# Routed expert tiles: gate and up projections produced already transposed from held weight copies, with rebalanced buffer counts

A Trainium2 kernel in Tile, reviewed for correctness before it was run.

## The reference

~~~python
import numpy as np
import jax
import jax.numpy as jnp
def _softmax(x, axis=-1):
    return jax.nn.softmax(x, axis=axis)
def _gelu(x):
    return jax.nn.gelu(x, approximate=True)
def _silu(x):
    return jax.nn.silu(x)
def _sigmoid(x):
    return jax.nn.sigmoid(x)
def _layernorm(x, axis=-1, eps=1e-05):
    m = jnp.mean(x, axis=axis, keepdims=True)
    v = jnp.var(x, axis=axis, keepdims=True)
    return (x - m) / jnp.sqrt(v + eps)
def _scatter_add(tgt, idx, src, axis=0):
    return tgt.at[idx].add(src)
def _segment_sum(src, seg, n):
    return jax.ops.segment_sum(src, seg, n)
kernel_name = 'mk_flamingo_gated_d1_seqx_r4_56dd21'
def setup_inputs(seed: int=0):
    np.random.seed(seed)
    _w = jnp.asarray
    def _rec_inputs():
        import jax
        import jax.numpy as jnp
        _rk = jax.random.key(seed)
        x = -0.0003929 + 0.9999 * jax.random.normal(jax.random.fold_in(_rk, 1), (4, 512, 256), jnp.float32)
        _lenS = 512 - jax.random.randint(jax.random.fold_in(_rk, 7), (4,), 0, max(1, 512 // 4) + 1, jnp.int32)
        _lenS2 = 1601 - jax.random.randint(jax.random.fold_in(_rk, 8), (4,), 0, max(1, 1601 // 4) + 1, jnp.int32)
        _ctx_768P = jax.random.normal(jax.random.fold_in(_rk, 11), (4, 16, 192), jnp.float32)
        _ctx_768c = jax.random.dirichlet(jax.random.fold_in(_rk, 511), 0.3 * jnp.ones((16,), jnp.float32), (4, 1601))
        _ctx_768t = jnp.einsum('bsk,bkd->bsd', _ctx_768c, _ctx_768P)
        _ctx_768t = _ctx_768t * jax.lax.rsqrt(jnp.mean(jnp.square(_ctx_768t)) + 1e-12) * 0.953939
        ctx_768 = -0.00055796 + 0.999787 * (_ctx_768t + 0.3 * jax.random.normal(jax.random.fold_in(_rk, 611), (4, 1601, 192), jnp.float32))
        _g = jax.random.normal(jax.random.fold_in(_rk, 9001), (2, 1), jnp.float32)
        _g = jnp.sign(_g) * jnp.maximum(jnp.abs(_g), 1.0) + (_g == 0) * 1.0
        g_xattn = _g[0]
        g_ffn = _g[1]
        return (x, ctx_768, g_xattn, g_ffn)
    x, ctx_768, g_xattn, g_ffn = _rec_inputs()
    def _L0_xattn_setup():
        import jax, jax.numpy as jnp
        import numpy as np
        IMAGE_DIM = 256
        TEXT_DIM = 192
        NUM_HEADS = 16
        HEAD_DIM = IMAGE_DIM // NUM_HEADS
        key = jax.random.key(seed)
        ks = jax.random.split(key, 14)
        B, N, M = (4, 1024, 128)
        s_img = 1.0 / np.sqrt(IMAGE_DIM)
        s_txt = 1.0 / np.sqrt(TEXT_DIM)
        s_ff = 1.0 / np.sqrt(2 * IMAGE_DIM)
        return {'x': jax.random.normal(ks[0], (B, N, IMAGE_DIM), jnp.float32), 'y': jax.random.normal(ks[1], (B, M, TEXT_DIM), jnp.float32), 'Wq': jax.random.normal(ks[2], (IMAGE_DIM, IMAGE_DIM), jnp.float32) * s_img, 'bq': jax.random.normal(ks[3], (IMAGE_DIM,), jnp.float32) * s_img, 'Wk': jax.random.normal(ks[4], (TEXT_DIM, IMAGE_DIM), jnp.float32) * s_txt, 'bk': jax.random.normal(ks[5], (IMAGE_DIM,), jnp.float32) * s_txt, 'Wv': jax.random.normal(ks[6], (TEXT_DIM, IMAGE_DIM), jnp.float32) * s_txt, 'bv': jax.random.normal(ks[7], (IMAGE_DIM,), jnp.float32) * s_txt, 'W1': jax.random.normal(ks[8], (IMAGE_DIM, 2 * IMAGE_DIM), jnp.float32) * s_img, 'b1': jax.random.normal(ks[9], (2 * IMAGE_DIM,), jnp.float32) * s_img, 'W2': jax.random.normal(ks[10], (2 * IMAGE_DIM, IMAGE_DIM), jnp.float32) * s_ff, 'b2': jax.random.normal(ks[11], (IMAGE_DIM,), jnp.float32) * s_ff}
    _L0_xattn_all = _L0_xattn_setup()
    _L0_xattn_in = {k: v for k, v in _L0_xattn_all.items() if k in ('Wq', 'bq', 'Wk', 'bk', 'Wv', 'bv', 'W1', 'b1', 'W2', 'b2')}
    del _L0_xattn_all
    def _L0_ffn_setup():
        import jax, jax.numpy as jnp
        import numpy as np
        B, S, H, I, E_ROUTED, TOP_K = (8, 512, 256, 512, 8, 2)
        def _expert(x, Wg, Wu, Wd):
            return jax.nn.silu(x @ Wg.T) * (x @ Wu.T) @ Wd.T
        key = jax.random.key(seed)
        ks = jax.random.split(key, 9)
        s = 0.02
        return {'x': jax.random.normal(ks[0], (B, S, H), dtype=jnp.float32), 'Wg_s': jax.random.normal(ks[1], (I, H), dtype=jnp.float32) * s, 'Wu_s': jax.random.normal(ks[2], (I, H), dtype=jnp.float32) * s, 'Wd_s': jax.random.normal(ks[3], (H, I), dtype=jnp.float32) * s, 'Wg': jax.random.normal(ks[4], (E_ROUTED, I, H), dtype=jnp.float32) * s, 'Wu': jax.random.normal(ks[5], (E_ROUTED, I, H), dtype=jnp.float32) * s, 'Wd': jax.random.normal(ks[6], (E_ROUTED, H, I), dtype=jnp.float32) * s, 'Wr': jax.random.normal(ks[7], (E_ROUTED, H), dtype=jnp.float32) * s, 'rb': jnp.zeros((E_ROUTED,), dtype=jnp.float32)}
    _L0_ffn_all = _L0_ffn_setup()
    _L0_ffn_in = {k: v for k, v in _L0_ffn_all.items() if k in ('Wg_s', 'Wu_s', 'Wd_s', 'Wg', 'Wu', 'Wd', 'Wr', 'rb')}
    del _L0_ffn_all
    return {'x': x, 'ctx_768': ctx_768, 'g_xattn': g_xattn, 'g_ffn': g_ffn, 'L0_xattn_Wq': _L0_xattn_in['Wq'], 'L0_xattn_bq': _L0_xattn_in['bq'], 'L0_xattn_Wk': _L0_xattn_in['Wk'], 'L0_xattn_bk': _L0_xattn_in['bk'], 'L0_xattn_Wv': _L0_xattn_in['Wv'], 'L0_xattn_bv': _L0_xattn_in['bv'], 'L0_xattn_W1': _L0_xattn_in['W1'], 'L0_xattn_b1': _L0_xattn_in['b1'], 'L0_xattn_W2': _L0_xattn_in['W2'], 'L0_xattn_b2': _L0_xattn_in['b2'], 'L0_ffn_Wg_s': _L0_ffn_in['Wg_s'], 'L0_ffn_Wu_s': _L0_ffn_in['Wu_s'], 'L0_ffn_Wd_s': _L0_ffn_in['Wd_s'], 'L0_ffn_Wg': _L0_ffn_in['Wg'], 'L0_ffn_Wu': _L0_ffn_in['Wu'], 'L0_ffn_Wd': _L0_ffn_in['Wd'], 'L0_ffn_Wr': _L0_ffn_in['Wr'], 'L0_ffn_rb': _L0_ffn_in['rb']}
def reference(x, ctx_768, g_xattn, g_ffn, L0_xattn_Wq, L0_xattn_bq, L0_xattn_Wk, L0_xattn_bk, L0_xattn_Wv, L0_xattn_bv, L0_xattn_W1, L0_xattn_b1, L0_xattn_W2, L0_xattn_b2, L0_ffn_Wg_s, L0_ffn_Wu_s, L0_ffn_Wd_s, L0_ffn_Wg, L0_ffn_Wu, L0_ffn_Wd, L0_ffn_Wr, L0_ffn_rb):
    import jax
    import jax.numpy as jnp
    def _L0_xattn_ref(x, y, Wq, bq, Wk, bk, Wv, bv, W1, b1, W2, b2):
        import jax, jax.numpy as jnp
        import numpy as np
        IMAGE_DIM = 256
        TEXT_DIM = 192
        NUM_HEADS = 16
        HEAD_DIM = IMAGE_DIM // NUM_HEADS
        B, N, _ = x.shape
        M = y.shape[1]
        q = (x @ Wq + bq).reshape(B, N, NUM_HEADS, HEAD_DIM)
        k = (y @ Wk + bk).reshape(B, M, NUM_HEADS, HEAD_DIM)
        v = (y @ Wv + bv).reshape(B, M, NUM_HEADS, HEAD_DIM)
        scale = 1.0 / np.sqrt(HEAD_DIM)
        scores = jnp.einsum('bnhd,bmhd->bhnm', q, k) * scale
        attn = jax.nn.softmax(scores, axis=-1)
        out = jnp.einsum('bhnm,bmhd->bnhd', attn, v).reshape(B, N, IMAGE_DIM)
        h = jax.nn.relu(out @ W1 + b1)
        return h @ W2 + b2
    def _L0_ffn_ref(x, Wg_s, Wu_s, Wd_s, Wg, Wu, Wd, Wr, rb):
        import jax, jax.numpy as jnp
        import numpy as np
        B, S, H, I, E_ROUTED, TOP_K = (8, 512, 256, 512, 8, 2)
        def _expert(x, Wg, Wu, Wd):
            return jax.nn.silu(x @ Wg.T) * (x @ Wu.T) @ Wd.T
        shared = _expert(x, Wg_s, Wu_s, Wd_s)
        logits = jnp.einsum('bsh,eh->bse', x, Wr) + rb
        probs = jax.nn.sigmoid(logits)
        scores, idx = jax.lax.top_k(probs, TOP_K)
        cw = (jax.nn.one_hot(idx, E_ROUTED, dtype=x.dtype) * scores[..., None]).sum(-2)
        out = shared
        for e in range(E_ROUTED):
            out = out + cw[..., e:e + 1] * _expert(x, Wg[e], Wu[e], Wd[e])
        return out
    x = x + jnp.tanh(g_xattn[0]) * _L0_xattn_ref(_layernorm(x, axis=-1), ctx_768, L0_xattn_Wq, L0_xattn_bq, L0_xattn_Wk, L0_xattn_bk, L0_xattn_Wv, L0_xattn_bv, L0_xattn_W1, L0_xattn_b1, L0_xattn_W2, L0_xattn_b2)
    x = x + jnp.tanh(g_ffn[0]) * _L0_ffn_ref(_layernorm(x, axis=-1), L0_ffn_Wg_s, L0_ffn_Wu_s, L0_ffn_Wd_s, L0_ffn_Wg, L0_ffn_Wu, L0_ffn_Wd, L0_ffn_Wr, L0_ffn_rb)
    return x
_drawn_inputs = setup_inputs
def setup_inputs(seed=0):
    import zlib
    import numpy as np
    out = dict(_drawn_inputs(seed))
    spreads = {'L0_ffn_rb': (0.0, 0.8)}
    factors = {'L0_xattn_bq': 8.0,
     'L0_xattn_bk': 64.0,
     'L0_ffn_Wg': 3.174,
     'L0_ffn_Wu': 3.135,
     'L0_ffn_Wd': 3.135,
     'L0_ffn_Wr': 3.669,
     'L0_ffn_Wg_s': 3.177,
     'L0_ffn_Wu_s': 2.908,
     'L0_ffn_Wd_s': 2.914}
    for name, (base, spread) in spreads.items():
        noise = np.random.default_rng([zlib.crc32(name.encode()), seed]).standard_normal(out[name].shape)
        drawn = base * np.exp(spread * noise) if base else spread * noise
        out[name] = jnp.asarray(drawn.astype(out[name].dtype))
    for name, factor in factors.items():
        out[name] = (out[name] * factor).astype(out[name].dtype)
    return out
~~~

## The kernel before

This version passed the check below.

Parts that the change does not touch are left out, as marked.

~~~python
import itertools
from contextlib import ExitStack
import concourse.bass as bass
import concourse.tile as tile
from concourse import mybir
from concourse.masks import make_identity, make_upper_triangular
from concourse._compat import with_exitstack
FP = mybir.dt.float32
AF = mybir.ActivationFunctionType
ALU = mybir.AluOpType
AX = mybir.AxisListType
PSUM = bass.MemoryType.PSUM
P = 128
EPS = 1e-5
HD = 16
HS = 32
HPG = P // HS
TOP = 2
I32 = mybir.dt.int32
U32 = mybir.dt.uint32
BF = mybir.dt.bfloat16
@with_exitstack
def kernel_body(
    ctx: ExitStack,
    tc: tile.TileContext,
    x: bass.AP,
    ctxT: bass.AP,
    gates: bass.AP,
    wq: bass.AP,
    bq: bass.AP,
    wk: bass.AP,
    bk: bass.AP,
    wv: bass.AP,
    bv: bass.AP,
    w1: bass.AP,
    b1: bass.AP,
    w2: bass.AP,
    b2: bass.AP,
    wgT: bass.AP,
    wuT: bass.AP,
    wdT: bass.AP,
    wrT: bass.AP,
    rb: bass.AP,
    sel: bass.AP,
    order: bass.AP,
    out: bass.AP,
):
    nc = tc.nc
    B, D, M = ctxT.shape
    NT, H = x.shape
    S = NT // B
    NTB = S // P
    G = wq.shape[1] // P
    NG = B * G
    NH = G * HPG
    KC = D // 2
    NKT = -(-M // P)
    NCH = 4
    CH = -(-M // NCH)
    chunks = [(c * CH, min(CH, M - c * CH)) for c in range(NCH)]
    NW = M // S
    assert S == NTB * P and NW * S < M and M - NW * S <= P and NTB * NW + 1 == NKT
    ktiles = [(t * P, min(P, M - t * P)) for t in range(NKT)]
    NE = wgT.shape[0]
    NR = NE - 1
    I = wgT.shape[2]
    NI = I // P
    NF = w1.shape[1] // P
    SCALE = 1.0 / HD**0.5
    const = ctx.enter_context(tc.tile_pool(name="const", bufs=1))
    resid = ctx.enter_context(tc.tile_pool(name="resid", bufs=1))
    ident = const.tile([P, P], FP, name="ident")
    make_identity(nc, ident)
    xs = []
    for b in range(B):
        xb = resid.tile([P, NTB, H], FP, name=f"xb{b}")
# ... lines 77 to 81 left out
    x2T = resid.tile([P, 2, NT], FP, name="x2T")
    TILES = (TOP * NT + NR * (P - 1)) // P
    rows_x = tc.dram_tile([NT, H], FP, name="rows_x")
    rows_y = tc.dram_tile([TOP * NT, H], FP, name="rows_y")
    lgt = resid.tile([P, NT // P, NR], FP, name="lgt")
# ... lines 87 to 97 left out
    gt = const.tile([P, 2], FP, name="gt")
    bq_t = const.tile([P, G], FP, name="bq_t")
    b1_t = const.tile([P, NF], FP, name="b1_t")
    rb_t = const.tile([P, NR], FP, name="rb_t")
    ord_t = const.tile([P, NR], FP, name="ord_t")
    wr_t = const.tile([P, 2, NR], FP, name="wr_t")
    w_sh = resid.tile([P, 6, I], FP, name="w_sh")
    last = ExitStack()
    p2 = last.enter_context(tc.tile_pool(name="p2", bufs=2))
    p1 = last.enter_context(tc.tile_pool(name="p1", bufs=1))
    w1_t = p1.tile([P, 2, NF * P], FP, name="w1_t")
    w2_t = p1.tile([P, NF, H], FP, name="w2_t")
    b2_t = p1.tile([P, H], FP, name="b2_t")
    xattn = ExitStack()
    sp2 = xattn.enter_context(tc.tile_pool(name="sp2", bufs=2, side="right"))
    sp1 = xattn.enter_context(tc.tile_pool(name="sp1", bufs=1, side="right"))
    esp = xattn.enter_context(tc.tile_pool(name="esp", bufs=10, side="right"))
    wq_t = sp1.tile([P, 2, G * P], FP, name="wq_t")
    wq_d = sp1.tile([P, 2, NH * HD], FP, name="wq_d")
    bq_d = sp1.tile([P, 2], FP, name="bq_d")
    wk_t = sp1.tile([KC + 1, 2, NH * HD], FP, name="wk_t")
    wv_t = sp1.tile([KC + 1, 2, G * P], FP, name="wv_t")
    ps_ms = ctx.enter_context(tc.tile_pool(name="ps_ms", bufs=1, space=PSUM))
    ps_av = ctx.enter_context(tc.tile_pool(name="ps_av", bufs=1, space=PSUM))
    ps_sc = xattn.enter_context(tc.tile_pool(name="ps_sc", bufs=3, space=PSUM))
    ps_mx = xattn.enter_context(tc.tile_pool(name="ps_mx", bufs=3, space=PSUM))
    ctx_t = sp1.tile([KC + 1, 2, M], FP, name="ctx_t")
    nc.vector.memset(ctx_t[KC : KC + 1, 1, :], 1.0)
    ks = [sp1.tile([P, M], FP, name=f"ks_{n}") for n in range(3)]
    qs = [sp1.tile([P, S], FP, name=f"qs_{n}") for n in range(2)]
    vs = [sp1.tile([P, NH, HS], FP, name=f"vs_{n}") for n in range(NKT + 2)]
    neg = sp1.tile([P, NTB, HPG, HS], FP, name="neg")
# ... lines 130 to 132 left out
    for n, t in enumerate(vs):
        engine = nc.gpsimd if n % 2 else nc.vector
        engine.memset(t[:, :, HD:], 1.0)
    def load_ctx(b, parts=((0, M),)):
        for o, n in parts:
# ... lines 138 to 141 left out
    wk_slots = p1.tile([P, NF, S], FP, tag="hid", name="wk_slots")[: KC + 1, :2, :]
# ... lines 143 to 177 left out
    tg = const.tile([P, 2], FP, name="tg")
    def ln_stats(mv, t, src):
        st = p2.tile([P, 6], FP, tag="bnst")
        nc.vector.bn_stats(st, src)
        nc.vector.bn_aggr(mv[:, t, :], st)
    mv1 = const.tile([P, NT // P, 2], FP, name="mv1")
    rstd1 = const.tile([P, NT // P], FP, name="rstd1")
    mv2 = const.tile([P, NT // P, 2], FP, name="mv2")
    rstd2 = const.tile([P, NT // P], FP, name="rstd2")
    xnT, qT, qA, mxs = {}, {}, {}, {}
    qd, kd, hid, oR, oS, oT, toks, ys = {}, {}, {}, {}, {}, {}, {}, {}
    def side():
        return ps_ms.tile([P, S], FP, tag="ms", name="ms")
# ... lines 191 to 194 left out
    def rstd_of(b, mv, rstd, engine):
        var = p2.tile([P, NTB], FP, tag="var")
        nc.vector.tensor_scalar(var, mv[:, rows(b), 1], EPS, None, ALU.add)
        first = p2.tile([P, NTB], I32, tag="first")
        nc.vector.tensor_scalar(first, var.bitcast(I32), 1, None, ALU.arith_shift_right)
        nc.vector.tensor_scalar(first, first, -1.0, float(0x5F3759DF), ALU.mult, ALU.add)
        y = first.bitcast(FP)
        engine.tensor_scalar(var, var, -0.5, None, ALU.mult)
        for n in range(3):
            sq = p2.tile([P, NTB], FP, tag="sq")
            engine.tensor_tensor(sq, y, y, ALU.mult)
            engine.tensor_tensor(sq, sq, var, ALU.mult)
            to = rstd[:, rows(b)]
            if engine is nc.vector:
                engine.scalar_tensor_tensor(to, sq, 1.5, y, ALU.add, ALU.mult)
            else:
                engine.tensor_scalar(sq, sq, 1.5, None, ALU.add)
                engine.tensor_tensor(to, y, sq, ALU.mult)
            y = to
    xn = {}
    def apply(b, mv, rstd, engine):
        xn[b] = p2.tile([P, NTB, H], FP, tag="xn", name=f"xn_{b}")
        for t in range(NTB):
            tt = b * NTB + t
            engine.tensor_scalar(
                xn[b][:, t, :],
                xs[b][:, t, :],
                mv[:, tt, 0:1],
                rstd[:, tt : tt + 1],
                ALU.subtract,
                ALU.mult,
            )
    def turned(b, c, dst, ps):
        ps = side() if ps is None else ps
        for t in range(NTB):
            nc.tensor.transpose(
                ps[:, t * P : (t + 1) * P], xn[b][:, t, c * P : (c + 1) * P], ident
            )
        nc.scalar.copy(dst, ps)
    def make_xnT(b, c, ps=None):
        if c == 0:
            xnT[b] = sp1.tile([P, 2, S], FP, tag="xnT", name=f"xnT_{b}")
# ... lines 237 to 239 left out
    def home_of(i):
        qT[i] = qs[i % 2]
        mxs[i] = sp2.tile([P, NTB, HPG, NCH], FP, tag="mxs", name=f"mxs_{i}")
    def first_q(i, ps=None):
        home_of(i)
        ps = side() if ps is None else ps
        for c in range(2):
            nc.tensor.matmul(
                ps,
                lhsT=wq_t[:, c, i * P : (i + 1) * P],
# ... lines 250 to 254 left out
    def make_q(b, h2, h):
        ps = side()
        n = half_of(h)
        for c in range(2):
            nc.tensor.matmul(
                ps[:, n],
                lhsT=wq_d[:, c, h2 * P : (h2 + 1) * P],
# ... lines 262 to 265 left out
        if not h:
            qd[b, h2] = sp1.tile([P, S], FP, tag="qd", name=f"qd_{b}_{h2}")
# ... lines 268 to 278 left out
    def make_k(b, h2, part, ps=None):
        if part == 0:
            kd[b, h2] = sp1.tile([P, M], FP, tag="kd", bufs=2, name=f"kd_{b}_{h2}")
        o, n = chunks[part]
        ps = side() if ps is None else ps
        for c in range(2):
            r = slice(0, KC + c)
            nc.tensor.matmul(
                ps[:, :n],
                lhsT=wk_t[r, c, h2 * P : (h2 + 1) * P],
# ... lines 289 to 291 left out
            )
        nc.scalar.copy(kd[b, h2][:, o : o + n], ps[:, :n])
    def spread(i, queues=(nc.sync,)):
        b, g = divmod(i, G)
# ... lines 296 to 302 left out
    def make_v(b, kt):
# ... lines 304 to 306 left out
        for c in range(2):
            r = slice(0, KC + c)
            nc.tensor.matmul(
                ps[:n, : NH * HD],
                lhsT=ctx_t[r, c, o : o + n],
# ... lines 312 to 314 left out
            )
        nc.scalar.copy(
            v_of(b, kt)[:n, :, :HD],
            ps[:n, : NH * HD].rearrange("p (h d) -> p h d", d=HD),
# ... lines 319 to 321 left out
    REST = M - NW * S
    def maximum(i, u, j, ps, n=0):
        last = u == NTB * NW
        qb, c = (n, NW) if last else divmod(u, NW)
        nc.tensor.matmul(
            ps[:, n * REST : (n + 1) * REST] if last else ps,
            lhsT=qT[i][slot_of(j), qb * P : (qb + 1) * P],
# ... lines 329 to 343 left out
    def run(burst):
        made = []
        for first, then, at, j, pool, tag in burst:
            made.append(pool.tile([P, S], FP, tag=tag, name=tag))
            first(*at, j, made[-1])
        for n in range(1, NTB):
            for (first, then, at, j, pool, tag), ps in zip(burst, made):
                if first is maximum and at[1] == NTB * NW:
                    first(*at, j, ps, n)
        return [lambda b=b, ps=ps: b[1](*b[2], b[3], ps) for b, ps in zip(burst, made)]
    def negate(i):
# ... lines 355 to 362 left out
    def turn_neg(i):
        negT[i] = side()
        for t in range(NTB):
            nc.tensor.transpose(
                negT[i][:, t * P : (t + 1) * P],
                neg[:, t].rearrange("p j d -> p (j d)"),
                ident,
            )
    def qA_add(i):
        qA[i] = sp2.tile([P, S], FP, tag="qA", name=f"qA_{i}")
        nc.vector.tensor_tensor(qA[i], qT[i], negT[i], ALU.add)
    def score(i, kt, j, ps):
        o, n = ktiles[kt]
        r = slot_of(j)
        nc.tensor.matmul(
            ps[:n, :], lhsT=ks[i % 3][r, o : o + n], rhs=qA[i][r, :], start=True, stop=True
        )
    es, avs = {}, {}
    def exponent(i, kt, j, ps):
        n = ktiles[kt][1]
        es[(i * NKT + kt) % 2, j] = esp.tile([P, S], FP, tag="es", name="es")
        nc.scalar.activation(es[(i * NKT + kt) % 2, j][:n], ps[:n], AF.Exp, scale=SCALE)
    av = {}
    def add_values(i, kt, h=None):
        b, g = divmod(i, G)
        if kt == 0:
            av[i] = ps_av.tile([P, S], FP, tag="av", name=f"av_{i}")
        n = ktiles[kt][1]
        cols = half_of(h)
        for j in range(HPG):
            nc.tensor.matmul(
                av[i][j * HS : (j + 1) * HS, cols],
                lhsT=v_of(b, kt)[:n, g * HPG + j, :],
                rhs=es[(i * NKT + kt) % 2, j][:n, cols],
# ... lines 397 to 399 left out
        if kt == NKT - 1 and h != 0:
            avs[i] = p2.tile([P, S], FP, tag="avs", name=f"avs_{i}")
            nc.vector.tensor_copy(avs[i], av[i])
    def collect(i):
        b, g = divmod(i, G)
        if g % 2 == 0:
            oR[b] = p1.tile([P, S], FP, tag="oR", name=f"oR_{i}")
            oS[b] = p1.tile([P, S], FP, tag="oS", name=f"oS_{i}")
# ... lines 408 to 412 left out
    LOTS = 8
    def divide(b, h2, t):
        if h2 == t == 0:
            oT[b] = p1.tile([P, 2, S], FP, tag="oT", name=f"oT_{b}")
        n = slice(t * S // LOTS, (t + 1) * S // LOTS)
        nc.vector.reciprocal(oS[b][:, n], oS[b][:, n])
        nc.vector.tensor_tensor(oT[b][:, h2, n], oR[b][:, n], oS[b][:, n], ALU.mult)
    def normalize(i):
        b, g = divmod(i, G)
        if g == 2:
            toks[b] = p1.tile([P, NTB, P], FP, tag="oS", name=f"toks_{b}")
        ps = side()
        for t in range(NTB):
            nc.tensor.transpose(
                ps[:, t * P : (t + 1) * P], avs[i][:, t * P : (t + 1) * P], ident
            )
        heads = ps.rearrange("p (t j d) -> p t j d", j=HPG, d=HS)
        rec = p2.tile([P, NTB, HPG, 1], FP, tag="rec")
# ... lines 431 to 434 left out
        nc.vector.tensor_tensor(
# ... lines 436 to 439 left out
            rec.to_broadcast([P, NTB, HPG, HD]),
            ALU.mult,
        )
    def make_oT(b):
        ps = side()
        for t in range(NTB):
            nc.tensor.transpose(ps[:, t * P : (t + 1) * P], toks[b][:, t, :], ident)
        nc.scalar.copy(oT[b][:, 1, :], ps)
    def mlp_in(b, f, h=None):
        if f == 0 and not h:
            hid[b] = p1.tile([P, NF, S], FP, tag="hid", name=f"hid_{b}")
        ps = side()
        n = half_of(h)
        for c in range(2):
            nc.tensor.matmul(
                ps[:, n],
                lhsT=w1_t[:, c, f * P : (f + 1) * P],
# ... lines 457 to 461 left out
    def mlp_out(b, t, h=None):
        ps = side()
        n = slice(0, H) if h is None else slice(h * H // 2, (h + 1) * H // 2)
        for f in range(NF):
            nc.tensor.matmul(
                ps[:, n],
                lhsT=hid[b][:, f, t * P : (t + 1) * P],
# ... lines 469 to 472 left out
        if not h:
            ys[b, t] = p2.tile([P, H], FP, tag="y", name=f"y_{b}_{t}")
        nc.vector.tensor_tensor(ys[b, t][:, n], ps[:, n], b2_t[:, n], ALU.add)
    def residual(b, t):
        xt = xs[b][:, t, :]
        nc.vector.scalar_tensor_tensor(xt, ys[b, t], tg[:, 0:1], xt, ALU.mult, ALU.add)
        ln_stats(mv2, b * NTB + t, xt)
    def route(b, part):
# ... lines 481 to 488 left out
        ts = range(NTB // 2 * (part - 2), NTB // 2 * (part - 1))
        ps = side().rearrange("p (t e) -> p t e", t=NTB)[:, : len(ts), :NR]
        for n, t in enumerate(ts):
            tt = b * NTB + t
            for c in range(2):
                nc.tensor.matmul(
                    ps[:, n, :],
                    lhsT=x2T[:, c, tt * P : (tt + 1) * P],
# ... lines 497 to 500 left out
        nc.vector.tensor_tensor(
            lgt[:, b * NTB + ts[0] : b * NTB + ts[-1] + 1, :],
            ps,
            rb_t.unsqueeze(1).to_broadcast([P, len(ts), NR]),
            ALU.add,
        )
    LAST = NG * NKT - 1
    late = {s: [] for s in range(-2, LAST + 1)}
    large = set()
    def put(where, i, kt, work, *args):
        if where is late and work not in (spread, spread_q, collect, divide, load_ctx, load_expert, stats1, rstd_of, apply, residual):
            large.add(i * NKT + kt)
        where[i * NKT + kt].append(lambda: work(*args))
    def put_all(i, kts, pieces):
        for kt, piece in zip(kts, pieces, strict=True):
# ... lines 516 to 562 left out
    def step(s):
# ... lines 564 to 590 left out
        if halves:
            add_values(*divmod(s, NKT), 1)
        for work in late[s]:
            work()
    with tc.manual_schedule(
        engines={
# ... lines 597 to 601 left out
    ):
        first_loads()
        for c in range(2):
            r = slice(0, KC + c)
            nc.scalar.copy(
                wk_t[r, c, :].rearrange("p (h d) -> p h d", d=HD),
                wk_slots[r, c, :].rearrange("p (h d) -> p h d", d=HS)[:, :, :HD],
# ... lines 609 to 613 left out
        for part in range(NCH):
            pool, tag = (ps_mx, "mx") if part == NCH - 1 else (ps_sc, "sc")
            make_k(0, 0, part, ps=pool.tile([P, S], FP, tag=tag, name="k0"))
        spread(0, (nc.sync, nc.scalar, nc.sync, nc.sync))
        make_k(0, 1, 0)
        for c in range(2):
            make_xnT(0, c, ps_mx.tile([P, S], FP, tag="mx", name="xnT0"))
        first_q(0, ps_sc.tile([P, S], FP, tag="sc", name="q0"))
        spread(1)
        for u in range(NKT):
# ... lines 624 to 632 left out
            if u == NCH:
                spread(2)
                other_loads()
                nc.scalar.activation(tg, gt, AF.Tanh)
                for c in range(2):
                    nc.scalar.copy(
                        wq_d[:, c, :].rearrange("p (h d) -> p h d", d=HD),
                        wq_t[:, c, :].rearrange("p (h d) -> p h d", d=HS)[:, :, :HD],
                    )
        for s in range(-2, LAST + 1):
            step(s)
    xattn.close()
    w_pool = ctx.enter_context(tc.tile_pool(name="w_pool", bufs=1, side="right"))
    up_pool = ctx.enter_context(tc.tile_pool(name="up_pool", bufs=2, side="right"))
    ps_g = ctx.enter_context(tc.tile_pool(name="ps_g", bufs=2, space=PSUM))
    ps_u = ctx.enter_context(tc.tile_pool(name="ps_u", bufs=2, space=PSUM))
    ps_o = ctx.enter_context(tc.tile_pool(name="ps_o", bufs=2, space=PSUM))
    w_all = w_pool.tile([P, NR, 6, I], FP, name="w_all")
    for e in range(NR):
        load_expert(e + 1, w_all[:, e])
    wd_sh = w_sh[:, 4:6, :].rearrange("p c (k h) -> p (c k) h", h=H)
    def shared_pieces(b):
        hT, gp = {}, {}
        def half(f, ps, off):
            for c in range(2):
                nc.tensor.matmul(
                    ps,
                    lhsT=w_sh[:, off + c, f * P : (f + 1) * P],
                    rhs=x2T[:, c, b * S : (b + 1) * S],
                    start=(c == 0),
                    stop=(c == 1),
                )
        def gate(f):
            gp[f] = ps_g.tile([P, S], FP, tag="g", name="gp")
            half(f, gp[f], 0)
        def up(f):
            ps = ps_u.tile([P, S], FP, tag="u", name="up")
            half(f, ps, 2)
            sg = up_pool.tile([P, S], FP, tag="sg")
            nc.scalar.activation(sg, gp[f], AF.Silu)
            hT[f] = up_pool.tile([P, S], FP, tag="hT", name=f"hT_{b}_{f}", bufs=6)
            nc.vector.tensor_tensor(hT[f], sg, ps, ALU.mult)
        def down(t):
            op = ps_o.tile([P, H], FP, tag="o", name="op")
            for f in range(NI):
                nc.tensor.matmul(
                    op,
                    lhsT=hT[f][:, t * P : (t + 1) * P],
                    rhs=wd_sh[:, f, :],
                    start=(f == 0),
                    stop=(f == NI - 1),
                )
            xt = xs[b][:, t, :]
            nc.vector.scalar_tensor_tensor(xt, op, tg[:, 1:2], xt, ALU.mult, ALU.add)
        for f in range(NI):
            yield lambda: gate(f)
            yield lambda: up(f)
        for t in range(NTB):
            yield lambda: down(t)
    shared = (piece for b in range(B) for piece in shared_pieces(b))
    def fill(n):
        for _ in range(n):
            next(shared)()
    with tc.manual_schedule(engines={mybir.EngineType.PE}):
        normalize(NG - 1)
        fill(1)
        make_oT(B - 1)
        fill(1)
        for f in range(NF):
            fill(1)
            mlp_in(B - 1, f)
        for t in range(NTB):
            fill(1)
            mlp_out(B - 1, t)
            residual(B - 1, t)
        rstd_of(B - 1, mv2, rstd2, nc.vector)
        apply(B - 1, mv2, rstd2, nc.vector)
        fill(2)
        for part in range(4):
            if part < 3:
                fill(1)
            route(B - 1, part)
    last.close()
    moe = ctx.enter_context(tc.tile_pool(name="moe", bufs=1, reuse_waits="tile"))
    work = ctx.enter_context(tc.tile_pool(name="work", bufs=2, reuse_waits="tile"))
    NTT = NT // P
    NJ = TOP * NTT
    shp = [P, NTT, NR]
    triu = moe.tile([P, P], FP, name="triu")
    make_upper_triangular(nc, triu, 1.0, diag=False)
    ones = moe.tile([P, P], FP, name="ones")
    nc.gpsimd.memset(ones, 1.0)
    steps_i = moe.tile([P, P], I32, name="steps_i")
    nc.gpsimd.iota(steps_i, pattern=[[1, P]], base=0, channel_multiplier=0)
    steps = moe.tile([P, P], FP, name="steps")
    nc.vector.tensor_copy(steps, steps_i)
    pair_i = moe.tile([P, NJ, 2], I32, name="pair_i")
    nc.gpsimd.iota(pair_i[:, :, 0], pattern=[[1, NJ]], base=-NJ, channel_multiplier=0)
    nc.gpsimd.iota(pair_i[:, :, 1], pattern=[[0, NJ]], base=0, channel_multiplier=1)
    pair = moe.tile([P, NJ, 2], BF, name="pair")
    nc.vector.tensor_copy(pair, pair_i)
    xg = [moe.tile([P, H], FP, name=f"xg_{n}") for n in range(4)]
    for t in xg:
        nc.gpsimd.memset(t, 0.0)
    prob = moe.tile(shp, FP, name="prob")
    picks = [moe.tile(shp, FP, name=f"pick{k}") for k in range(TOP)]
    cws = [moe.tile([P, NTT], FP, name=f"cw{k}") for k in range(TOP)]
    tile_e = moe.tile([1, TILES], I32, name="tile_e")
    tiles_used = moe.tile([1, 1], I32, name="tiles_used")
    place = moe.tile([P, NJ], FP, name="place")
    at_tile = moe.tile([P, NJ], FP, name="at_tile")
    at_row = moe.tile([P, NJ], FP, name="at_row")
    dest = moe.tile([P, TILES], U32, name="dest")
    token = moe.tile([P, TILES], U32, name="token")
    hits = moe.tile(shp, FP, name="hits")
    both = moe.tile(shp, FP, name="both")
    def choose():
        ordb = ord_t.unsqueeze(1).to_broadcast(shp)
        nc.scalar.activation(prob, lgt, AF.Sigmoid)
        left = moe.tile(shp, FP, name="left")
        top = moe.tile([P, NTT, 1], FP, name="top")
        top2 = top.rearrange("p t o -> p (t o)")
        def first_best(dst, src):
            nc.vector.tensor_reduce(top2, src, AX.X, ALU.max)
            nc.vector.tensor_tensor(hits, src, top.to_broadcast(shp), ALU.is_equal)
            nc.vector.tensor_tensor(hits, hits, ordb, ALU.mult)
            nc.vector.tensor_reduce(top2, hits, AX.X, ALU.max)
            nc.vector.tensor_tensor(dst, ordb, top.to_broadcast(shp), ALU.is_equal)
        first_best(picks[0], prob)
        nc.vector.scalar_tensor_tensor(left, picks[0], -2.0, prob, ALU.mult, ALU.add)
        first_best(picks[1], left)
        nc.vector.tensor_tensor(both, picks[0], picks[1], ALU.add)
    def find_places():
        flat = both.rearrange("p t e -> p (t e)")
        before = ps_ms.tile([P, S], FP, tag="ms", name="before")[:, : NTT * NR]
        nc.tensor.matmul(before, lhsT=triu, rhs=flat, start=True, stop=True)
        total = ps_av.tile([P, S], FP, tag="av", name="total")[:, : NTT * NR]
        nc.tensor.matmul(total, lhsT=ones, rhs=flat, start=True, stop=True)
        tot = moe.tile(shp, FP, name="tot")
        nc.vector.tensor_copy(tot.rearrange("p t e -> p (t e)"), total)
        acc = [moe.tile(shp, FP, name=f"acc{k}") for k in range(2)]
# ... lines 774 to 781 left out
        count = src[:, NTT - 1, :]
        wide = [P, NR, NTT]
        full = moe.tile(wide, FP, name="full")
        marks = moe.tile([P, NTT], FP, name="marks")
        nc.vector.tensor_scalar(marks, steps[:, :NTT], float(P), None, ALU.mult)
        nc.vector.tensor_tensor(
            full,
# ... lines 789 to 792 left out
        used = moe.tile([P, NR], FP, name="used")
        nc.vector.tensor_reduce(used, full, AX.X, ALU.add)
        ends = [moe.tile([P, NR], FP, name=f"ends{k}") for k in range(2)]
        end, d, k = used, 1, 0
        while d < NR:
            dst = ends[k]
            nc.vector.tensor_copy(dst[:, :d], end[:, :d])
            nc.vector.tensor_tensor(dst[:, d:], end[:, d:], end[:, : NR - d], ALU.add)
            end, d, k = dst, 2 * d, 1 - k
        base = moe.tile([P, NR], FP, name="base")
        nc.vector.tensor_tensor(base, end, used, ALU.subtract)
        nc.vector.tensor_scalar(base, base, float(P), None, ALU.mult)
        row = moe.tile(shp, FP, name="row")
        nc.vector.tensor_tensor(row, src, tot, ALU.subtract)
        nc.vector.tensor_tensor(
            row, row, before.rearrange("p (t e) -> p t e", e=NR), ALU.add
        )
        nc.vector.tensor_tensor(
            row, row, base.unsqueeze(1).to_broadcast(shp), ALU.add
        )
        for k in range(TOP):
            nc.vector.tensor_tensor(hits, picks[k], row, ALU.mult)
            nc.vector.tensor_reduce(
                place[:, k * NTT : (k + 1) * NTT], hits, AX.X, ALU.add
            )
        nc.vector.tensor_scalar(
            at_tile, place, 1.0 / P, -(P - 1) / (2.0 * P), ALU.mult, ALU.add
        )
        nc.vector.tensor_scalar(at_tile, at_tile, 1.5 * 2.0**23, None, ALU.add)
        nc.vector.tensor_scalar(at_tile, at_tile, -1.5 * 2.0**23, None, ALU.add)
        nc.vector.scalar_tensor_tensor(
            at_row, at_tile, -float(P), place, ALU.mult, ALU.add
        )
        owner = [1, TILES, NR]
        past = moe.tile(owner, FP, name="past")
        nc.vector.tensor_tensor(
            past,
            end[0:1].unsqueeze(1).to_broadcast(owner),
            steps[0:1, :TILES].unsqueeze(2).to_broadcast(owner),
            ALU.is_le,
        )
        te = moe.tile([1, TILES], FP, name="te")
        nc.vector.tensor_reduce(te, past, AX.X, ALU.add)
        nc.vector.tensor_scalar(tile_e, te, float(NR - 1), None, ALU.min)
        nc.vector.tensor_copy(tiles_used, end[0:1, NR - 1 : NR])
    PART = 8
    whose = {}
    def invert(part):
        js = slice(part * PART, (part + 1) * PART)
        if part == 0:
            whose[0] = ps_av.tile([P, S], FP, tag="av", name="whose")[:, : 2 * TILES]
        rows_of = [P, PART, P]
        tiles_of = [P, PART, TILES]
        both_of = [P, PART, 2, TILES]
        in_row = work.tile(rows_of, BF, tag="in_row", bufs=3, name="in_row")
        nc.vector.tensor_tensor(
            in_row,
            at_row[:, js].unsqueeze(2).to_broadcast(rows_of),
            steps.unsqueeze(1).to_broadcast(rows_of),
            ALU.is_equal,
        )
        in_tile = work.tile(tiles_of, BF, tag="in_tile", name="in_tile")
        nc.vector.tensor_tensor(
            in_tile,
            at_tile[:, js].unsqueeze(2).to_broadcast(tiles_of),
            steps[:, :TILES].unsqueeze(1).to_broadcast(tiles_of),
            ALU.is_equal,
        )
        values = work.tile(both_of, BF, tag="values", name="values")
        nc.vector.tensor_tensor(
            values,
            in_tile.unsqueeze(2).to_broadcast(both_of),
            pair[:, js].unsqueeze(3).to_broadcast(both_of),
            ALU.mult,
        )
        for j in range(PART):
            at = part * PART + j
            nc.tensor.matmul(
                whose[0],
                lhsT=in_row[:, j, :],
                rhs=values[:, j].rearrange("p k t -> p (k t)"),
                start=(at == 0),
                stop=(at == NJ - 1),
            )
    def addresses():
        d = moe.tile([P, TILES], FP, name="dest_f")
        nc.vector.tensor_scalar(d, whose[0][:, :TILES], float(P), float(NJ * P), ALU.mult, ALU.add)
        nc.vector.tensor_tensor(d, d, whose[0][:, TILES:], ALU.add)
        nc.vector.tensor_copy(dest, d)
        second = moe.tile([P, TILES], FP, name="second")
        nc.vector.tensor_scalar(second, d, float(NT), None, ALU.is_ge)
        nc.vector.scalar_tensor_tensor(d, second, -float(NT), d, ALU.mult, ALU.add)
        nc.vector.tensor_copy(token, d)
    def weights():
        for k in range(TOP):
            nc.vector.tensor_tensor(hits, picks[k], prob, ALU.mult)
            nc.vector.tensor_reduce(cws[k], hits, AX.X, ALU.add)
            nc.vector.tensor_scalar(cws[k], cws[k], tg[:, 1:2], None, ALU.mult)
    w_flat = w_all.rearrange("p e c i -> p (e c i)")
    owners = {}
    xT = {}
    hid2 = {}
    hT2 = {}
    def fetch(i):
        if i < TILES:
            nc.gpsimd.indirect_dma_start(
                out=xg[i % 4],
                out_offset=None,
                in_=rows_x,
                in_offset=bass.IndirectOffsetOnAxis(ap=token[:, i : i + 1], axis=0),
                bounds_check=NT - 1,
                oob_is_err=False,
            )
    def take(i):
        ps = ps_ms.tile([P, S], FP, tag="ms", name="tx")[:, :H].rearrange(
            "p (c n) -> p c n", n=P
        )
        for c in range(2):
            nc.tensor.transpose(ps[:, c, :], xg[i % 4][:, c * P : (c + 1) * P], ident)
        xT[i] = work.tile([P, 2, P], FP, tag="xT", name=f"xT_{i}")
        nc.scalar.copy(xT[i], ps)
    def half(i, ps, off):
        for c in range(2):
            nc.tensor.matmul(
                ps,
                lhsT=xT[i][:, c, :],
                rhs=w_flat[:, bass.ds(owners[i] + (off + c) * I, I)],
                start=(c == 0),
                stop=(c == 1),
            )
    def turn(i):
        ps = ps_av.tile([P, S], FP, tag="av", name="th").rearrange("p (f n) -> p f n", n=P)
        for f in range(NI):
            nc.tensor.transpose(ps[:, f, :], hid2[i][:, f * P : (f + 1) * P], ident)
        hT2[i] = work.tile([P, NI, P], FP, tag="hT2", name=f"hT2_{i}")
        nc.scalar.copy(hT2[i], ps)
    def give(i):
        ps = ps_o.tile([P, H], FP, tag="o", name="y_ps")
        for f in range(NI):
            nc.tensor.matmul(
                ps,
                lhsT=hT2[i][:, f, :],
                rhs=w_flat[:, bass.ds(owners[i] + 4 * I + f * H, H)],
                start=(f == 0),
                stop=(f == NI - 1),
            )
        y = work.tile([P, H], FP, tag="y", bufs=3)
        nc.vector.tensor_copy(y, ps)
        ins = nc.gpsimd.indirect_dma_start(
            out=rows_y,
            out_offset=bass.IndirectOffsetOnAxis(ap=dest[:, i : i + 1], axis=0),
            in_=y,
            in_offset=None,
            bounds_check=TOP * NT - 1,
            oob_is_err=False,
        )
        tc.declare_no_dep(ins.ins, group="results", reason="the rows of different pairs differ")
        tc.add_to_no_dep_group("results", ins.ins)
    def own(i):
        e = nc.tensor.value_load(tile_e[0:1, i : i + 1], min_val=0, max_val=NR - 1)
        owners[i] = nc.tensor.snap(e * (6 * I))
    def run_tiles(first, end):
        for i in range(first, end):
            own(i)
            gp = ps_g.tile([P, I], FP, tag="g", name="gp")
            half(i, gp, 0)
            if i > first:
                turn(i - 1)
            up = ps_u.tile([P, I], FP, tag="u", name="up")
            half(i, up, 2)
            sg = work.tile([P, I], FP, tag="sg")
            nc.scalar.activation(sg, gp, AF.Silu)
            hid2[i] = work.tile([P, I], FP, tag="hid2", name=f"hid2_{i}")
            nc.vector.tensor_tensor(hid2[i], sg, up, ALU.mult)
            if i + 1 < end:
                take(i + 1)
            fetch(i + 3)
            if i > first:
                give(i - 1)
            if i == SURE - 2:
                n_used.append(nc.values_load(tiles_used, min_val=0, max_val=TILES))
    n_used = []
    SURE = TOP * NT // P + NR // 2 - 1
    with tc.manual_schedule(engines={mybir.EngineType.PE, mybir.EngineType.Pool}):
        choose()
        fill(5)
        find_places()
        fill(6)
        for part in range(NJ // PART):
            invert(part)
            fill(1)
        addresses()
        for i in range(3):
            fetch(i)
        weights()
        fill(3)
        take(0)
        run_tiles(0, SURE)
        fill(2)
        turn(SURE - 1)
        fill(1)
        give(SURE - 1)
    with tc.If(n_used[0] > SURE):
        with tc.manual_schedule(engines={mybir.EngineType.PE, mybir.EngineType.Pool}):
            take(SURE)
            run_tiles(SURE, TILES)
            turn(TILES - 1)
            give(TILES - 1)
    with tc.manual_schedule(
        engines={mybir.EngineType.PE, mybir.EngineType.DVE, mybir.EngineType.Pool}
    ):
        yk = {}
        for b in range(B):
            for k in range(TOP):
                yk[b, k] = w_all[:, TOP * b + k, 0:2, :].rearrange(
                    "p c (k h) -> p (c k) h", h=H
                )
                r = k * NT + b * S
                nc.sync.dma_start(
                    out=yk[b, k],
                    in_=rows_y[r : r + S, :].rearrange("(t p) h -> p t h", p=P),
                )
        def store(b, t):
            r = b * S + (t - 1) * P
            nc.sync.dma_start(
                out=out[r : r + 2 * P, :].rearrange("(t p) h -> p t h", p=P),
                in_=xs[b][:, t - 1 : t + 1, :],
            )
        def weight(b, t, k):
            return cws[k][:, b * NTB + t : b * NTB + t + 1]
        def add(b, t, k):
            xt = xs[b][:, t, :]
            nc.vector.scalar_tensor_tensor(
                xt, yk[b, k][:, t, :], weight(b, t, k), xt, ALU.mult, ALU.add
            )
            if t % 2 and k == TOP - 1:
                store(b, t)
        adds = iter([(b, t, k) for b in range(B) for t in range(NTB) for k in range(TOP)])
        def adding(n):
            for at in itertools.islice(adds, n):
                add(*at)
        fill(4)
        adding(6)
        fill(2)
        adding(7)
        fill(2)
        adding(4)
        for t in range(NTB):
            fill(1)
            adding(3)
        adding(B * NTB * TOP)
def _laid_out(inputs):
# ... lines 1045 to 1048 left out
    n = nh * HS
    def slots(w, fill=0.0):
        w = w.reshape(-1, nh, HD)
        s = np.zeros((w.shape[0], nh, HS), f)
        s[:, :, :HD] = w
        s[:, :, HD] = fill
        return s.reshape(-1, n)
    def columns(v):
# ... lines 1057 to 1088 left out
def kernel(**inputs):
# ... lines 1090 to 1094 left out
    for name, v in _laid_out(inputs).items():
        v = np.ascontiguousarray(v)
        arrays[f"in_{name}"] = v
        args.append(
            nc.dram_tensor(f"in_{name}", v.shape, mybir.dt.from_np(v.dtype), kind="ExternalInput").ap()
        )
    shape = np.asarray(inputs["x"]).shape
    flat = (shape[0] * shape[1], shape[2])
    args.append(nc.dram_tensor("out", flat, FP, kind="ExternalOutput").ap())
    with tile.TileContext(nc) as tc:
# ... lines 1105 to 1108 left out
~~~

## The change

The routed-expert loop used to compute each token tile's hidden activations with tokens on partitions, then turn them with four PE transposes and a PSUM evacuation before the down projection. This version makes the expert's gate and up weights the stationary operand, so the hidden activations come out with features on partitions and feed the down projection directly. The Vector and Scalar engines copy each tile's gate and up weights, at a register-held expert offset, into a double-buffered `held` tile two tiles ahead. Two buffer counts are lowered to make room for the copies.

~~~diff
--- before.py
+++ after.py
@@ -669,9 +669,9 @@
             ps = ps_u.tile([P, S], FP, tag="u", name="up")
             half(f, ps, 2)
             sg = up_pool.tile([P, S], FP, tag="sg")
             nc.scalar.activation(sg, gp[f], AF.Silu)
-            hT[f] = up_pool.tile([P, S], FP, tag="hT", name=f"hT_{b}_{f}", bufs=6)
+            hT[f] = up_pool.tile([P, S], FP, tag="hT", name=f"hT_{b}_{f}", bufs=5)
             nc.vector.tensor_tensor(hT[f], sg, ps, ALU.mult)
         def down(t):
             op = ps_o.tile([P, H], FP, tag="o", name="op")
             for f in range(NI):
@@ -843,9 +843,9 @@
             whose[0] = ps_av.tile([P, S], FP, tag="av", name="whose")[:, : 2 * TILES]
         rows_of = [P, PART, P]
         tiles_of = [P, PART, TILES]
         both_of = [P, PART, 2, TILES]
-        in_row = work.tile(rows_of, BF, tag="in_row", bufs=3, name="in_row")
+        in_row = work.tile(rows_of, BF, tag="in_row", name="in_row")
         nc.vector.tensor_tensor(
             in_row,
             at_row[:, js].unsqueeze(2).to_broadcast(rows_of),
             steps.unsqueeze(1).to_broadcast(rows_of),
@@ -890,9 +890,9 @@
             nc.vector.tensor_scalar(cws[k], cws[k], tg[:, 1:2], None, ALU.mult)
     w_flat = w_all.rearrange("p e c i -> p (e c i)")
     owners = {}
     xT = {}
-    hid2 = {}
+    held = {}
     hT2 = {}
     def fetch(i):
         if i < TILES:
             nc.gpsimd.indirect_dma_start(
@@ -910,29 +910,35 @@
         for c in range(2):
             nc.tensor.transpose(ps[:, c, :], xg[i % 4][:, c * P : (c + 1) * P], ident)
         xT[i] = work.tile([P, 2, P], FP, tag="xT", name=f"xT_{i}")
         nc.scalar.copy(xT[i], ps)
+    def hold(i):
+        if i < TILES:
+            held[i] = work.tile([P, 4, I], FP, tag="held", name=f"held_{i}")
+            flat = held[i].rearrange("p c i -> p (c i)")
+            for engine, copy, o in (
+                (nc.vector, nc.vector.tensor_copy, 0),
+                (nc.scalar, nc.scalar.copy, 2 * I),
+            ):
+                e = engine.value_load(tile_e[0:1, i : i + 1], min_val=0, max_val=NR - 1)
+                at = engine.snap(e * (6 * I))
+                copy(flat[:, o : o + 2 * I], w_flat[:, bass.ds(at + o, 2 * I)])
     def half(i, ps, off):
-        for c in range(2):
-            nc.tensor.matmul(
-                ps,
-                lhsT=xT[i][:, c, :],
-                rhs=w_flat[:, bass.ds(owners[i] + (off + c) * I, I)],
-                start=(c == 0),
-                stop=(c == 1),
-            )
-    def turn(i):
-        ps = ps_av.tile([P, S], FP, tag="av", name="th").rearrange("p (f n) -> p f n", n=P)
         for f in range(NI):
-            nc.tensor.transpose(ps[:, f, :], hid2[i][:, f * P : (f + 1) * P], ident)
-        hT2[i] = work.tile([P, NI, P], FP, tag="hT2", name=f"hT2_{i}")
-        nc.scalar.copy(hT2[i], ps)
+            for c in range(2):
+                nc.tensor.matmul(
+                    ps[:, f * P : (f + 1) * P],
+                    lhsT=held[i][:, off + c, f * P : (f + 1) * P],
+                    rhs=xT[i][:, c, :],
+                    start=(c == 0),
+                    stop=(c == 1),
+                )
     def give(i):
         ps = ps_o.tile([P, H], FP, tag="o", name="y_ps")
         for f in range(NI):
             nc.tensor.matmul(
                 ps,
-                lhsT=hT2[i][:, f, :],
+                lhsT=hT2[i][:, f * P : (f + 1) * P],
                 rhs=w_flat[:, bass.ds(owners[i] + 4 * I + f * H, H)],
                 start=(f == 0),
                 stop=(f == NI - 1),
             )
@@ -955,19 +961,18 @@
         for i in range(first, end):
             own(i)
             gp = ps_g.tile([P, I], FP, tag="g", name="gp")
             half(i, gp, 0)
-            if i > first:
-                turn(i - 1)
             up = ps_u.tile([P, I], FP, tag="u", name="up")
             half(i, up, 2)
             sg = work.tile([P, I], FP, tag="sg")
             nc.scalar.activation(sg, gp, AF.Silu)
-            hid2[i] = work.tile([P, I], FP, tag="hid2", name=f"hid2_{i}")
-            nc.vector.tensor_tensor(hid2[i], sg, up, ALU.mult)
+            hT2[i] = work.tile([P, I], FP, tag="hT2", name=f"hT2_{i}")
+            nc.vector.tensor_tensor(hT2[i], sg, up, ALU.mult)
             if i + 1 < end:
                 take(i + 1)
             fetch(i + 3)
+            hold(i + 2)
             if i > first:
                 give(i - 1)
             if i == SURE - 2:
                 n_used.append(nc.values_load(tiles_used, min_val=0, max_val=TILES))
@@ -983,21 +988,20 @@
             fill(1)
         addresses()
         for i in range(3):
             fetch(i)
+        for i in range(2):
+            hold(i)
         weights()
         fill(3)
         take(0)
         run_tiles(0, SURE)
-        fill(2)
-        turn(SURE - 1)
-        fill(1)
+        fill(3)
         give(SURE - 1)
     with tc.If(n_used[0] > SURE):
         with tc.manual_schedule(engines={mybir.EngineType.PE, mybir.EngineType.Pool}):
             take(SURE)
             run_tiles(SURE, TILES)
-            turn(TILES - 1)
             give(TILES - 1)
     with tc.manual_schedule(
         engines={mybir.EngineType.PE, mybir.EngineType.DVE, mybir.EngineType.Pool}
     ):
~~~

## The check

The check is the build for the chip, then a run in the instruction-level simulator with its race detector on. The run must end, and the outputs must be finite and agree with the reference within bounds. The ways it can end:

A. it passes
B. a data race: two accesses to the same memory (SBUF, PSUM or DRAM) that nothing orders, a PSUM bank conflict among them
C. a semaphore race: a wait that different increments can meet, or an increment or clear that is not ordered with a wait and can change what the wait sees
D. deadlock or hang: instructions wait on each other for ever, whether the build finds the cycle, the simulator stops, or the run times out
E. NaN or inf turns up in an output or on the way
F. wrong values: finite, but they differ from the reference by more than the check allows
G. a read of memory that was never written or still holds another tile's data, or an access out of bounds
H. the build refuses the kernel: no space, an operand or instruction that the hardware rules do not allow, or a check of the builder such as low-precision accumulation
I. the chip stops the program with an error

## The review, before the run

**Layout and indices.** `held` is `[P, 4, I]`. DVE fills flat columns 0..2I from `at`, and ACT fills 2I..4I from `at + 2I`. In `w_all` (`[P, NR, 6, I]`) these are gate chunks 0 and 1 and up chunks 2 and 3, matching `half(i, gp, 0)` and `half(i, up, 2)`. The highest read ends at 7·3072 + 2048 = 23552, below 24576. Every column is written.

**Matmul.** `lhsT=held[..., f*P:(f+1)*P]` with `rhs=xT[i][:, c, :]` gives features by tokens. `give` takes `hT2[i][:, f*P:(f+1)*P]` as lhsT with K = features, the layout that `turn` used to produce. The order over `c` is unchanged, so numerics are unchanged.

**PSUM.** Four accumulation groups share one bank, but each closes before the next starts. By the Trainium skill's PSUM page, a start clears bits and not data, so finished columns survive. `route` already relies on this. Banks are 1+1+2+2+2 = 8.

**SBUF.** Per partition, in bytes:
- const and resid: about 46.7k.
- `w_all`: 98304.
- `up_pool`: 14336.
- `moe`: about 15.2k.
- `work`: about 37.6k, of which `held` is 16384.

The sum is about 212.1k against about 212,800 (about 208 KiB). The untouched attention phase adds up to about 212.4k from visible tiles alone, and it built. The space is tight but should fit.

**Reduced buffers.** `hT` needs four live tiles per batch, and every `down` precedes the next batch's `gate` in PE order, so five slots suffice. `in_row` with two slots only makes part n+2 wait for part n's matmuls.

**Fill count.** 15 + 21 + 12 = 48 pieces, as before. `fill(3)` replaces 2 + 1.

**Slots in the main loop.** `hold(i + 2)` follows `half(i)`, whose matmuls free the slot. `hT2` has at most two live tiles, since `give(i-1)` precedes `half(i+1)`. `xT` needs one, since `take(i+1)` follows `half(i)`. No cycle appears in straight-line code.

**Two writers of one tile.** `held` is written by DVE and ACT. Both must wait for the PE reads of the previous occupant, and PE must wait for both. Every earlier rotating `work` tile had one writer. Tile should order both.

**Registers.** `value_load` and `snap` now run on DVE and ACT, which the `manual_schedule` regions around `run_tiles` do not pin. `tile_e` is ready early, so the scheduler could hoist many loads above copies still waiting for slots and lengthen register lives. `values_load` already shows that these engines can load registers. The number of live registers is not bounded by any line.

**WAR on `w_all`.** The final `yk` DMAs overwrite `w_all`. The new DVE and ACT reads are ordinary tracked reads of it.

**Least trusted place: the If.** SURE = 35 and TILES = 39. The loop before the If runs `hold(35)` and `hold(36)`, so both `held` slots are occupied on entry and their only readers, `half(35)` and `half(36)`, are inside. Inside, `hold(37)` and `hold(38)` need those slots back. That works if a tile created outside can be released by its last reader within the If. If releases wait until the block ends, `hold(37)` never gets a slot and the build reports a deadlock. The old code has no such case: `take(SURE)` sits inside the If, `give(SURE - 1)` is before it, and `xg` is four fixed tiles. No line settles this. The in-branch order itself is sound, since `half(35)` precedes `hold(37)`.

If the branch is skipped, the two held tiles are simply unread.

The dataflow, numerics and space hold up. What remains is how the If handles slots, then register pressure.

A 0.49, B 0.06, C 0.01, D 0.26, E 0.01, F 0.03, G 0.03, H 0.10, I 0.01

Forecast: A

## The result

The version deadlocked.

~~~text
DeadlockException: Deadlock detected!
Tile held_37_12001 (needed by I-12021, InstTensorCopy from kernel.py::924) is waiting for a slot of tag 'held' of pool 'work' (bufs=2); all of that tag's slots are held by held_35_11815, held_36_11894.
If the tiles on a line above must be live at the same time, raise bufs= for their tag or give some of them another tag.
  line 1108, in kernel: with tile.TileContext(nc) as tc:
~~~

## The repair

A later version passed the same check. Against the failing version:

~~~diff
--- before.py
+++ after.py
@@ -725,18 +725,19 @@
     steps_i = moe.tile([P, P], I32, name="steps_i")
     nc.gpsimd.iota(steps_i, pattern=[[1, P]], base=0, channel_multiplier=0)
     steps = moe.tile([P, P], FP, name="steps")
     nc.vector.tensor_copy(steps, steps_i)
     pair_i = moe.tile([P, NJ, 2], I32, name="pair_i")
     nc.gpsimd.iota(pair_i[:, :, 0], pattern=[[1, NJ]], base=-NJ, channel_multiplier=0)
     nc.gpsimd.iota(pair_i[:, :, 1], pattern=[[0, NJ]], base=0, channel_multiplier=1)
     pair = moe.tile([P, NJ, 2], BF, name="pair")
     nc.vector.tensor_copy(pair, pair_i)
+    held = [moe.tile([P, 4, I], FP, name=f"held_{n}") for n in range(2)]
     xg = [moe.tile([P, H], FP, name=f"xg_{n}") for n in range(4)]
     for t in xg:
         nc.gpsimd.memset(t, 0.0)
     prob = moe.tile(shp, FP, name="prob")
     picks = [moe.tile(shp, FP, name=f"pick{k}") for k in range(TOP)]
     cws = [moe.tile([P, NTT], FP, name=f"cw{k}") for k in range(TOP)]
     tile_e = moe.tile([1, TILES], I32, name="tile_e")
     tiles_used = moe.tile([1, 1], I32, name="tiles_used")
     place = moe.tile([P, NJ], FP, name="place")
@@ -885,19 +886,18 @@
         nc.vector.tensor_copy(token, d)
     def weights():
         for k in range(TOP):
             nc.vector.tensor_tensor(hits, picks[k], prob, ALU.mult)
             nc.vector.tensor_reduce(cws[k], hits, AX.X, ALU.add)
             nc.vector.tensor_scalar(cws[k], cws[k], tg[:, 1:2], None, ALU.mult)
     w_flat = w_all.rearrange("p e c i -> p (e c i)")
     owners = {}
     xT = {}
-    held = {}
     hT2 = {}
     def fetch(i):
         if i < TILES:
             nc.gpsimd.indirect_dma_start(
                 out=xg[i % 4],
                 out_offset=None,
                 in_=rows_x,
                 in_offset=bass.IndirectOffsetOnAxis(ap=token[:, i : i + 1], axis=0),
                 bounds_check=NT - 1,
@@ -907,33 +907,32 @@
         ps = ps_ms.tile([P, S], FP, tag="ms", name="tx")[:, :H].rearrange(
             "p (c n) -> p c n", n=P
         )
         for c in range(2):
             nc.tensor.transpose(ps[:, c, :], xg[i % 4][:, c * P : (c + 1) * P], ident)
         xT[i] = work.tile([P, 2, P], FP, tag="xT", name=f"xT_{i}")
         nc.scalar.copy(xT[i], ps)
     def hold(i):
         if i < TILES:
-            held[i] = work.tile([P, 4, I], FP, tag="held", name=f"held_{i}")
-            flat = held[i].rearrange("p c i -> p (c i)")
+            flat = held[i % 2].rearrange("p c i -> p (c i)")
             for engine, copy, o in (
                 (nc.vector, nc.vector.tensor_copy, 0),
                 (nc.scalar, nc.scalar.copy, 2 * I),
             ):
                 e = engine.value_load(tile_e[0:1, i : i + 1], min_val=0, max_val=NR - 1)
                 at = engine.snap(e * (6 * I))
                 copy(flat[:, o : o + 2 * I], w_flat[:, bass.ds(at + o, 2 * I)])
     def half(i, ps, off):
         for f in range(NI):
             for c in range(2):
                 nc.tensor.matmul(
                     ps[:, f * P : (f + 1) * P],
-                    lhsT=held[i][:, off + c, f * P : (f + 1) * P],
+                    lhsT=held[i % 2][:, off + c, f * P : (f + 1) * P],
                     rhs=xT[i][:, c, :],
                     start=(c == 0),
                     stop=(c == 1),
                 )
     def give(i):
         ps = ps_o.tile([P, H], FP, tag="o", name="y_ps")
         for f in range(NI):
             nc.tensor.matmul(
                 ps,
@@ -983,28 +982,35 @@
         fill(5)
         find_places()
         fill(6)
         for part in range(NJ // PART):
             invert(part)
             fill(1)
         addresses()
         for i in range(3):
             fetch(i)
+        weights()
+    every = {
+        mybir.EngineType.PE,
+        mybir.EngineType.Activation,
+        mybir.EngineType.DVE,
+        mybir.EngineType.Pool,
+    }
+    with tc.manual_schedule(engines=every):
         for i in range(2):
             hold(i)
-        weights()
         fill(3)
         take(0)
         run_tiles(0, SURE)
         fill(3)
         give(SURE - 1)
     with tc.If(n_used[0] > SURE):
-        with tc.manual_schedule(engines={mybir.EngineType.PE, mybir.EngineType.Pool}):
+        with tc.manual_schedule(engines=every):
             take(SURE)
             run_tiles(SURE, TILES)
             give(TILES - 1)
     with tc.manual_schedule(
         engines={mybir.EngineType.PE, mybir.EngineType.DVE, mybir.EngineType.Pool}
     ):
         yk = {}
         for b in range(B):
             for k in range(TOP):
~~~

## Which parts matter

Each of these was run through the same check:

- only the part of the repair at lines 734 to 734 (from `xg = [moe.tile([P, H], FP, name=f"xg_{n}") for n in range(4)]`) of the failing version: was refused by the build ("ValueError: Not enough space for pool "work" with 36.6875 kb per partition, max_allocated=0 in MemoryType.SB. There was 21.40625 kb per partition left /   Pool allocated at kernel.py:717 /   line 1110, in kernel: kernel_body(tc, *args)")
- only the part of the repair at lines 930 to 930 (from `lhsT=held[i][:, off + c, f * P : (f + 1) * P],`) of the failing version: deadlocked, as before
- only the part of the repair at lines 992 to 994 (from `for i in range(2):`) of the failing version: deadlocked, as before
- the repair without its part at lines 916 to 917 (from `held[i] = work.tile([P, 4, I], FP, tag="held", name=f"held_{i}")`) of the failing version: was refused by the build ("IndexError: list assignment index out of range /   line 1116, in kernel: kernel_body(tc, *args) /   line 1004, in kernel_body: run_tiles(0, SURE)")
- the repair without its part at lines 930 to 930 (from `lhsT=held[i][:, off + c, f * P : (f + 1) * P],`) of the failing version: was refused by the build ("IndexError: list index out of range /   line 1115, in kernel: kernel_body(tc, *args) /   line 1003, in kernel_body: run_tiles(0, SURE)")
- the repair without its part at lines 1001 to 1001 (from `with tc.manual_schedule(engines={mybir.EngineType.PE, mybir.EngineType`) of the failing version: passed the check

## Why

**Where the slots stand.** The faulty structure is a rotating tile carried across the conditional: `held[i] = work.tile([P, 4, I], FP, tag="held", name=f"held_{i}")`, filled two trips ahead by `hold(i + 2)`. The pool `work` has `bufs=2`.

SURE is 2·2048/128 + 8/2 − 1 = 35, and TILES is (4096 + 8·127)//128 = 39. `run_tiles(0, SURE)` makes trips 0 to 34. Trip 33 calls `hold(35)` and trip 34 calls `hold(36)`. Both tiles are therefore written before `with tc.If(n_used[0] > SURE):`, and their only readers, `half(35, ...)` and `half(36, ...)`, are inside it.

**Waiter and holders in code order.**
1. `held_35` and `held_36` are written before the If.
2. Inside it, trip 35 reads `held_35` in `half`.
3. Later in trip 35, `hold(37)` needs a slot. One of its two copies is the waiter that the tool names.
4. Trip 36 reads `held_36`.

`held_36` rightly keeps its slot, because its readers come after the waiter. `held_35` is the one that should have been freed, because its readers come before the waiter. The message still counts it as held.

**Why it is not freed (inferred).** A tile's release depends on all its accessors, and an If is scheduled as one unit. A skipped branch never runs `half(35)`, so the slot of a tile opened outside seems to be given back only after the block, on both paths. The block waits for the slot, and the release waits for the block. The tool lists only the tag `held`.

**What cures it.** The cure, as far as the runs show, is making `held` two fixed tiles in `moe`. That is one change in four places: the new list, the removed `held = {}`, the removed allocation in `hold`, and the index `held[i % 2]` in `hold` and `half`. No `held` slot then has to change hands. The copy for tile 37 writes `held[1]` and waits for the matmuls of tile 35, which read the same tile. The real reuse order is kept, so this is a cure and not a silencing.

The runs agree that these places belong together:
- The list alone is refused for space. Two more 8 KiB tiles leave 21.40625 kb, while `work`, still holding its own pair, asks for 36.6875.
- Leaving the old allocation in fails with an IndexError, since `hold(2)` assigns past a list of two.
- Leaving `held[i]` in `half` fails likewise.
- `held[i % 2]` alone still deadlocks. With the dictionary kept, it would read only tiles 0 and 1, so that run says little about the original cycle.

**What does not cure it.** The part at lines 992 to 994 alone (moving `weights()`, pinning all four engines before the If) still deadlocked. Pinning them inside the If is not needed: the repair without it passed.

**Other ways out (not run).** Raising `bufs` to 3 should not fit: about 37.4 kb is available to `work`, and it would need 44.69; on this reading `hold(38)` would also still want a fourth slot. Issuing `hold(35)` and `hold(36)` only inside the If should also break the cycle.

**Not settled.** No run keeps the rotating tiles with every engine pinned inside the If, so the scheduler's order there is not strictly excluded. Nor does any run show whether the fixed tiles pass without the part at lines 992 to 994.

## On a chip

The build stopped, so no program exists to harm a chip. The in-branch order, `half(35)` before `hold(37)`, could be satisfied at run time, so the cycle lies in Tile's slot bookkeeping; this rests on the tool message and the code.

## The review in hindsight

The review found the right place and described the failure almost as the tool reported it: "If releases wait until the block ends, `hold(37)` never gets a slot and the build reports a deadlock." It still forecast A, with D at 0.26.

The step that went wrong is the weight given to a condition that was itself rightly stated, "That works if a tile created outside can be released by its last reader within the If", followed by "No line settles this". The review let the open question fall on the passing side.

The code gave grounds for the other side. The branch is conditional on `n_used[0] > SURE`, so `half(35)` and `half(36)` do not run on one path and cannot alone return the slots for both paths. The review then noted that "If the branch is skipped, the two held tiles are simply unread" without asking what frees them. It had also observed that no rotating tile crossed the If before: `xg` is fixed tiles, `take(SURE)` is inside, and `give(SURE - 1)` comes before. That pattern was a warning about the new prefetch.

Its space estimate held: about 37.6k bytes for `work` agrees with the tool's 36.6875 kb. Its trip counts were right too.

## What to carry to other kernels

When a change adds prefetch to a loop that is split around an If, list each rotating tile written before the block and read inside it. If such tiles fill their tag and the block asks that tag for another slot, expect a deadlock at build, even when the last reader stands before the new request in code. Fixed tiles indexed by trip parity, such as `held[i % 2]`, passed here with the same prefetch distance, in runs that also pinned four engines before the If. Move the storage rather than add to it: the fixed pair on top of the old tag was refused for space.
